# A change to a kernel

A Trainium2 kernel in Tile for eight cores. Each change is traced through the code before it is run; then its result is given, and at the end why.

## The inputs

From the reference program:

~~~python
kernel_name = 'mk_adaln_d1_jaxref_r8_829cce'
~~~

The reference program's inputs, by name, type and shape, before any split over the cores:

~~~text
L0_attn_x: bfloat16 [2, 512, 256]
L0_attn_Wq: bfloat16 [256, 256]
L0_attn_bq: bfloat16 [256]
L0_attn_Wk: bfloat16 [64, 256]
L0_attn_bk: bfloat16 [64]
L0_attn_Wv: bfloat16 [64, 256]
L0_attn_bv: bfloat16 [64]
L0_attn_Wo: bfloat16 [256, 256]
L0_attn_bo: bfloat16 [256]
L0_ffn_w_gate: bfloat16 [256, 8]
L0_ffn_w1: bfloat16 [8, 256, 1024]
L0_ffn_w2: bfloat16 [8, 1024, 256]
L0_c: bfloat16 [2, 256]
L0_wmod: bfloat16 [256, 1536]
~~~

## The kernel

This version passes the check below.

~~~python
import numpy as np
import ml_dtypes
from concourse import bass, mybir
BF = mybir.dt.bfloat16
F16 = mybir.dt.float16
F32 = mybir.dt.float32
U32 = mybir.dt.uint32
ALU = mybir.AluOpType
ACT = mybir.ActivationFunctionType
AX = mybir.AxisListType
ENG = mybir.EngineType
GROUPS = [list(range(8))]
ALL = ("core_a", "core_b", "hbm")
UNITS = [[0], [1], [2, 3], [4, 5], [6], [7]]
def input_shard_spec():
    return {
        "L0_attn_x": ("core_a", None, None),
        "L0_c": ("core_a", None),
        "L0_ffn_w1": (ALL, None, None),
        "L0_ffn_w2": (ALL, None, None),
    }
def _tables():
    inv = 1.0 / 10000.0 ** (np.arange(0, 8, 2, dtype=np.float64) / 8)
    ang = np.arange(512, dtype=np.float64)[:, None] * inv[None, :]
    c8 = np.concatenate([np.cos(ang), np.cos(ang)], -1)
    s8 = np.concatenate([-np.sin(ang), np.sin(ang)], -1)
    cs = np.concatenate([c8, s8], -1) * 8.0 ** -0.25
    kt = np.zeros((128, 65), np.float32)
    kt[:, 0:64] = cs.reshape(4, 128, 16).transpose(1, 0, 2).reshape(128, 64)
    kt[1, 64] = kt[4, 64] = -1.0
    own = np.zeros((8, 128, 28), np.float32)
    for r in range(8):
        own[r, :, 0:16] = cs[128 * (r % 4):128 * (r % 4) + 128]
        own[r, :, 16 + r] = 1.0
        own[r, :, 24 + r % 4] = 1.0
    p = np.arange(128)
    ident = np.eye(128)
    upper = (p[:, None] < p[None, :]).astype(np.float32)
    iota1 = np.broadcast_to(np.arange(1, 129), (128, 128))
    return own.reshape(1024, 28), kt, ident.astype(ml_dtypes.bfloat16), np.concatenate([upper, iota1], 1).astype(ml_dtypes.bfloat16)
def kernel(tc, ins, outs):
    nc = tc.nc
    out = outs[0]
    V, S, G, T = nc.vector, nc.scalar, nc.gpsimd, nc.tensor
    own_np, kt_np, id_np, cb_np = _tables()
    own_d = nc.inline_tensor(own_np, "own_tab")
    kt_d = nc.inline_tensor(kt_np, "rope_tab")
    id_d = nc.inline_tensor(id_np, "id_tab")
    cb_d = nc.inline_tensor(cb_np, "bf_tab")
    with tc.tile_pool(name="sb", bufs=1) as sb, tc.tile_pool(name="ps", bufs=1, space=bass.MemoryType.PSUM) as pp:
        def t(name, shape, dt=F32):
            return sb.tile(shape, dt, name=name)
        def pA(shape, dt=F32):
            return pp.tile(shape, dt, name="A", tag="A", bufs=3)
        def pB(shape, dt=F32):
            return pp.tile(shape, dt, name="B", tag="B", bufs=3)
        def pC(shape, dt=F32):
            return pp.tile(shape, dt, name="C", tag="C", bufs=1)
        def pO(shape, dt=F32):
            return pp.tile(shape, dt, name="O", tag="O", bufs=1)
        xa = t("xa", [128, 4, 256], BF)
        wkv = t("wkv", [128, 256], BF)
        wq = t("wq", [128, 2, 256], BF)
        cT = t("cT", [128, 2], BF)
        wm = t("wm", [128, 2, 1536], BF)
        ident = t("ident", [128, 128], BF)
        cb = t("cb", [128, 256], BF)
        ktab = t("ktab", [128, 65])
        owt = t("owt", [128, 28])
        xo = t("xo", [128, 256], BF)
        brow = t("brow", [1, 384], BF)
        bob = t("bob", [128, 256], BF)
        wo = t("wo", [128, 2, 256], BF)
        wg = t("wg", [128, 2, 8], BF)
        w1 = t("w1", [128, 2, 1024], BF)
        w2 = t("w2", [128, 8, 256], BF)
        x = ins["L0_attn_x"]
        nc.sync.dma_start(out=cT[:], in_=ins["L0_c"][0, :].rearrange("(k p) -> p k", p=128))
        nc.sync.dma_start(out=xa[:], in_=x[0, :, :].rearrange("(t p) f -> p t f", p=128))
        nc.sync.dma_start(out=ident[:], in_=id_d[:, :])
        nc.sync.dma_start(out=wm[:, :, 0:512], in_=ins["L0_wmod"][:, 0:512].rearrange("(k p) f -> p k f", p=128))
        nc.sync.dma_start(out=wq[:], in_=ins["L0_attn_Wq"][:, :].rearrange("(k p) f -> p k f", p=128))
        nc.sync.dma_start(out=brow[:, 0:256], in_=ins["L0_attn_bq"].rearrange("(a f) -> a f", a=1))
        nc.sync.dma_start(out=brow[:, 320:384], in_=ins["L0_attn_bv"].rearrange("(a f) -> a f", a=1))
        nc.sync.dma_start(out=ktab[:], in_=kt_d[:, :])
        nc.sync.dma_start(out=wm[:, :, 512:1536], in_=ins["L0_wmod"][:, 512:1536].rearrange("(k p) f -> p k f", p=128))
        nc.sync.dma_start(out=wo[:], in_=ins["L0_attn_Wo"][:, :].rearrange("(k p) f -> p k f", p=128))
        nc.sync.dma_start(out=wg[:], in_=ins["L0_ffn_w_gate"][:, :].rearrange("(k p) e -> p k e", p=128))
        nc.sync.dma_start(out=bob[:], in_=ins["L0_attn_bo"].rearrange("(a f) -> a f", a=1).to_broadcast([128, 256]))
        nc.sync.dma_start(out=cb[:], in_=cb_d[:, :])
        nc.sync.dma_start(out=w1[:], in_=ins["L0_ffn_w1"][0, :, :].rearrange("(k p) f -> p k f", p=128))
        nc.sync.dma_start(out=w2[:], in_=ins["L0_ffn_w2"][0, :, :].rearrange("(k p) f -> p k f", p=128))
        pidg = G.partition_id()
        upper = cb[:, 0:128]
        iota1 = cb[:, 128:256]
        sel = owt[:, 16:24]
        ones = t("ones", [128, 128], BF)
        kb = t("kb", [128, 4, 8, 32], BF)
        qb = t("qb", [128, 4, 8, 32], BF)
        kz = t("kz", [128, 8, 512], BF)
        qB = t("qB", [128, len(UNITS), 512], BF)
        m6 = t("m6", [128, 2, 2, 128], BF)
        R6 = t("R6", [128, 5, 128], BF)
        va = t("va", [128, 4, 8, 17], F16)
        b6 = t("b6", [1, 128], BF)
        mhalf = t("mhalf", [128, 4])
        tiny = t("tiny", [128, 2])
        en = t("en", [128, 2])
        sil = t("sil", [128, 2])
        shl = t("shl", [128, 2, 2], BF)
        st = t("st", [128, 4, 6])
        mv = t("mv", [128, 4, 2])
        ve = t("ve", [128, 4])
        sm = t("sm", [128, 5, 3])
        st4 = t("st4", [128, 4, 3])
        tab = t("tab", [128, 4, 16])
        tabo = t("tabo", [128, 16])
        xT = t("xT", [128, 2, 512], BF)
        xTo = t("xTo", [128, 2, 128], BF)
        mc = t("mc", [128, 2, 2])
        wT = t("wT", [128, 2, 384], BF)
        whl = t("whl", [128, 2, 2, 384], BF)
        w6h = t("w6h", [128, 384], BF)
        w6 = t("w6", [128, 384], BF)
        R6T = t("R6T", [128, 640], BF)
        k1 = t("k1", [128, 4, 8, 8])
        k2 = t("k2", [128, 4, 8, 8])
        q1 = t("q1", [128, 4, 8, 8])
        q2 = t("q2", [128, 4, 8, 8])
        qf = t("qf", [128, 256])
        v32 = t("v32", [128, 4, 64])
        qA = t("qA", [128, 2, 512], BF)
        mr = t("mr", [128, 1024])
        mr4 = mr[:].rearrange("p (a f) -> p a f", a=4)
        def mod_cols(ps, j, col):
            n = 0
            for k in range(2):
                for h in range(2):
                    T.matmul(ps[:, j:j + 1], wm[:, k, col:col + 128], shl[:, k, h:h + 1], start=(n == 0), stop=(n == 3))
                    n += 1
        gab = t("gab", [128, 2, 256])
        sgn = t("sgn", [128, 2, 256])
        r0 = t("r0", [128, 256])
        cb1 = t("cb1", [128, 256], BF)
        sbr = t("sbr", [128, 256], BF)
        woT = t("woT", [128, 2, 256], BF)
        w32 = t("w32", [128, 2, 256])
        wof = t("wof", [128, 2, 2, 256], BF)
        sc = t("sc", [128, 4])
        sbh = t("sbh", [128, 2, 2], BF)
        wgm = t("wgm", [128, 2, 8])
        wgh = t("wgh", [128, 2, 2, 8], BF)
        gcs = t("gcs", [128, 2, 8])
        wpt = pA([128, 512])
        def warm(n, c=4):
            for i in range(n):
                T.matmul(wpt[:, 0:c * 128].rearrange("p (a f) -> p a f", a=c), ones[:], ones[:].unsqueeze(1).to_broadcast([128, c, 128]), start=True, stop=True)
        def clip(a, src):
            G.tensor_scalar(sgn[:, a, :], mr4[:, src, :], 0.0, 0.5, ALU.is_ge, ALU.subtract)
            G.tensor_mul(gab[:, a, :], mr4[:, src, :], sgn[:, a, :])
            G.tensor_scalar(gab[:, a, :], gab[:, a, :], 0.125, 4.0, ALU.max, ALU.mult)
            G.tensor_mul(gab[:, a, :], gab[:, a, :], sgn[:, a, :])
        def mod_rest():
            clip(0, 0)
            for k in range(2):
                G.tensor_mul(w32[:, k, :], woT[:, k, :], gab[:, 0, :])
            G.tensor_copy(wof[:, 0, :, :], w32[:])
            G.tensor_sub(wof[:, 1, :, :], w32[:], wof[:, 0, :, :])
            G.tensor_mul(r0[:], gab[:, 0, :], bob[:])
            G.tensor_add(r0[:], r0[:], xo[:])
            G.tensor_scalar(cb1[:], mr4[:, 2, :], 1.0, None, ALU.add)
            G.tensor_copy(sbr[:], mr4[:, 1, :])
            clip(1, 3)
        with tc.manual_schedule(engines={ENG.PE, ENG.DVE, ENG.Activation, ENG.Pool}):
            V.memset(ones[:], 1.0)
            V.memset(tiny[:], 0.0)
            V.memset(m6[:].bitcast(F32), 0.0)
            V.memset(R6[:].bitcast(F32), 0.0)
            V.memset(b6[:], 0.0)
            V.memset(kb[:].bitcast(F32), 0.0)
            V.memset(b6[:, 0:3], 1.0)
            V.memset(qb[:].bitcast(F32), 0.0)
            G.dma_start(out=xo[:], in_=x[0, bass.ds((pidg % 4) * 128, 128), :])
            G.dma_start(out=owt[:], in_=own_d[bass.ds(pidg * 128, 128), :])
            G.memset(mhalf[:], -0.5)
            G.memset(kz[:, 0:4, :].bitcast(F32), 0.0)
            G.memset(kb[:, :, :, 24:25], 1.0)
            G.memset(va[:, :, :, 8:9], 1.0)
            S.activation(tiny[:], tiny[:], ACT.Exp)
            S.activation(en[:], cT[:], ACT.Exp, scale=-1.0)
            nc.scalar.dma_start(out=wkv[0:64, :], in_=ins["L0_attn_Wk"][:, :])
            nc.scalar.dma_start(out=wkv[64:128, :], in_=ins["L0_attn_Wv"][:, :])
            nc.scalar.dma_start(out=brow[:, 256:320], in_=ins["L0_attn_bk"].rearrange("(a f) -> a f", a=1))
            V.tensor_scalar(en[:], en[:], 1.0, None, ALU.add)
            V.reciprocal(en[:], en[:])
            V.tensor_mul(sil[:], cT[:], en[:])
            V.tensor_copy(shl[:, :, 0], sil[:])
            V.tensor_sub(shl[:, :, 1], sil[:], shl[:, :, 0])
            warm(6)
            warm(1, 2)
            xps = pB([128, 2, 4, 128], BF)
            for i in range(4):
                for k in range(2):
                    T.transpose(xps[:, k, i, :], xa[:, i, k * 128:(k + 1) * 128], ident[:])
            S.copy(xT[:], xps[:].rearrange("p k i q -> p k (i q)"))
            warm(1, 2)
            mps = pC([128, 4])
            for j in range(4):
                mod_cols(mps, j, j * 128)
            for i in range(4):
                V.bn_stats(st[:, i, :], xa[:, i, :])
            for i in range(4):
                V.bn_aggr(mv[:, i, :], st[:, i, :])
            V.tensor_scalar(ve[:], mv[:, :, 1], 1e-5, None, ALU.add)
            V.tensor_scalar(sm[:, 0:4, 1], mv[:, :, 0], -1.0, None, ALU.mult)
            V.tensor_copy(mc[:, 0, :], mps[:, 0:2])
            V.tensor_scalar(mc[:, 1, :], mps[:, 2:4], 1.0, None, ALU.add)
            mc6 = mc[:].rearrange("p a k -> p k a").unsqueeze(3).to_broadcast([128, 2, 2, 3])
            def m6v(h):
                return m6[:, h, :, 0:6].rearrange("p k (a r) -> p k a r", a=2)
            V.tensor_copy(m6v(0), mc6)
            V.tensor_sub(m6v(1), mc6, m6v(0))
            wps = pB([128, 2, 384], BF)
            for k in range(2):
                for q in range(2):
                    T.transpose(wps[:, k, q * 128:(q + 1) * 128], wq[:, q, k * 128:(k + 1) * 128], ident[:])
                T.transpose(wps[:, k, 256:384], wkv[:, k * 128:(k + 1) * 128], ident[:])
            ops = pO([128, 2, 128], BF)
            for k in range(2):
                T.transpose(ops[:, k, :], xo[:, k * 128:(k + 1) * 128], ident[:])
            for k in range(2):
                S.copy(wT[:, k, :], wps[:, k, :])
            S.copy(xTo[:], ops[:])
            warm(1, 2)
            w6p = pA([128, 384])
            for k in range(2):
                for h in range(2):
                    T.matmul(w6p[:], m6[:, h, k, :], wT[:, k, :], start=(h == 0 and k == 0), stop=False)
            T.matmul(w6p[:], b6[:], brow[:], start=False, stop=True)
            def whl_hi(cs):
                for k in range(2):
                    V.tensor_scalar(whl[:, 0, k, cs], wT[:, k, cs], mc[:, 1, k:k + 1], None, ALU.mult)
            def whl_lo(cs):
                for k in range(2):
                    V.scalar_tensor_tensor(whl[:, 1, k, cs], wT[:, k, cs], mc[:, 1, k:k + 1], whl[:, 0, k, cs], ALU.mult, ALU.subtract)
            ckv, cq = slice(256, 384), slice(0, 256)
            whl_hi(ckv)
            whl_lo(ckv)
            whl_hi(cq)
            G.tensor_tensor(sm[:, 0:4, 2], ve[:], mhalf[:], ALU.pow)
            G.tensor_tensor(sm[:, 0:4, 0], ve[:], sm[:, 0:4, 2], ALU.mult)
            R6v = R6[:, :, 0:6].rearrange("p t (a r) -> p t a r", a=2)
            for sl in (slice(0, 4), slice(4, 5)):
                if sl.start == 4:
                    G.tensor_tensor(st4[:], sm[:, 0:4, :], owt[:, 24:28].unsqueeze(2).to_broadcast([128, 4, 3]), ALU.mult)
                    G.tensor_tensor(st4[:, 0:2, :], st4[:, 0:2, :], st4[:, 2:4, :], ALU.add)
                    G.tensor_tensor(tab[:], ktab[:, 0:64].rearrange("p (t f) -> p t f", t=4), sm[:, 0:4, 2:3].to_broadcast([128, 4, 16]), ALU.mult)
                    G.tensor_tensor(sm[:, 4, :], st4[:, 0, :], st4[:, 1, :], ALU.add)
                G.tensor_copy(R6v[:, sl, :, 0:2], sm[:, sl, 0:2].unsqueeze(3).to_broadcast([128, sl.stop - sl.start, 2, 2]))
                G.tensor_sub(R6v[:, sl, :, 2], sm[:, sl, 0:2], R6v[:, sl, :, 0])
            G.tensor_tensor(tabo[:], owt[:, 0:16], sm[:, 4, 2:3].to_broadcast([128, 16]), ALU.mult)
            G.memset(kz[:, 4:8, :].bitcast(F32), 0.0)
            S.copy(w6h[:], w6p[:])
            V.scalar_tensor_tensor(w6[:], w6h[:], ktab[:, 64:65], w6p[:], ALU.mult, ALU.add)
            whl_lo(cq)
            rps = pC([128, 4, 128], BF)
            for i in range(4):
                T.transpose(rps[:, i, :], R6[:, i, :], ident[:])
            S.copy(R6T[:, 0:512], rps[:].rearrange("p t q -> p (t q)"))
            kvp = pB([128, 4, 128])
            qp = pB([128, 256])
            for h in range(2):
                for k in range(2):
                    for i in range(4):
                        T.matmul(kvp[:, i, :], xT[:, k, i * 128:(i + 1) * 128], whl[:, h, k, 256:384], start=(i == 0 and k == 0 and h == 0), stop=False, skip_group_check=True)
            for k in range(2):
                T.matmul(qp[:], xTo[:, k, :], whl[:, 0, k, 0:256], start=(k == 0), stop=False)
            for i in range(4):
                T.matmul(kvp[:, i, :], R6T[:, i * 128:(i + 1) * 128], w6[:, 256:384], start=False, stop=(i == 3), skip_group_check=True)
            rpo = pO([128, 128], BF)
            T.transpose(rpo[:], R6[:, 4, :], ident[:])
            S.copy(R6T[:, 512:640], rpo[:])
            for k in range(2):
                T.matmul(qp[:], xTo[:, k, :], whl[:, 1, k, 0:256], start=False, stop=False)
            T.matmul(qp[:], R6T[:, 512:640], w6[:, 0:256], start=False, stop=True)
            S.copy(qf[:], qp[:])
            wps2 = pC([128, 2, 256], BF)
            for k in range(2):
                for q in range(2):
                    T.transpose(wps2[:, k, q * 128:(q + 1) * 128], wo[:, q, k * 128:(k + 1) * 128], ident[:])
            S.copy(woT[:], wps2[:])
            rp = [pA([128, 512]), pA([128, 512])]
            def mod_rows(c):
                n = 0
                for k in range(2):
                    for h in range(2):
                        T.matmul(rp[c][:], shl[:, k, h:h + 1].to_broadcast([128, 128]), wm[:, k, 512 + c * 512:1024 + c * 512], start=(n == 0), stop=(n == 3))
                        n += 1
            mod_rows(0)
            cps = pC([128, 4])
            for j in range(4):
                mod_cols(cps, j, 768 + j * 128)
            kk = kvp[:, :, 0:64].rearrange("p t (g d) -> p t g d", g=8)
            qv = qp[:].rearrange("p (g i d) -> p i g d", g=8, i=4)
            qfv = qf[:].rearrange("p (g i d) -> p i g d", g=8, i=4)
            def ktb(a, b):
                return tab[:, :, a:b].unsqueeze(2).to_broadcast([128, 4, 8, b - a])
            def qtb(a, b):
                return tabo[:, a:b].unsqueeze(1).unsqueeze(1).to_broadcast([128, 4, 8, b - a])
            G.tensor_tensor(q2[:, :, :, 0:4], qfv[:, :, :, 4:8], qtb(8, 12), ALU.mult)
            G.tensor_tensor(q2[:, :, :, 4:8], qfv[:, :, :, 0:4], qtb(12, 16), ALU.mult)
            V.tensor_tensor(k1[:], kk, ktb(0, 8), ALU.mult)
            V.tensor_tensor(k2[:, :, :, 0:4], kk[:, :, :, 4:8], ktb(8, 12), ALU.mult)
            V.tensor_tensor(k2[:, :, :, 4:8], kk[:, :, :, 0:4], ktb(12, 16), ALU.mult)
            V.tensor_add(k1[:], k1[:], k2[:])
            V.tensor_copy(kb[:, :, :, 0:8], k1[:])
            S.copy(kb[:, :, :, 16:24], k1[:])
            V.tensor_tensor(q1[:], qv, qtb(0, 8), ALU.mult)
            V.tensor_sub(kb[:, :, :, 8:16], k1[:], kb[:, :, :, 0:8])
            h0, h1 = slice(0, 4), slice(4, 8)
            V.tensor_add(q1[:, :, h0, :], q1[:, :, h0, :], q2[:, :, h0, :])
            V.tensor_copy(qb[:, :, h0, 0:8], q1[:, :, h0, :])
            G.tensor_copy(qb[:, :, h0, 8:16], q1[:, :, h0, :])
            V.tensor_sub(qb[:, :, h0, 16:24], q1[:, :, h0, :], qb[:, :, h0, 0:8])
            G.tensor_add(q1[:, :, h1, :], q1[:, :, h1, :], q2[:, :, h1, :])
            G.tensor_copy(qb[:, :, h1, 0:8], q1[:, :, h1, :])
            G.tensor_copy(qb[:, :, h1, 8:16], q1[:, :, h1, :])
            G.tensor_sub(qb[:, :, h1, 16:24], q1[:, :, h1, :], qb[:, :, h1, 0:8])
            def k_transpose(gh):
                for i in range(4):
                    T.transpose(kps[gh][:, i, :], kb[:, i, gh * 4:gh * 4 + 4, :].rearrange("p g f -> p (g f)"), ident[:])
            def k_copy(g):
                j = g % 4
                S.copy(kz[32 * j:32 * j + 32, g, :], kps[g // 4][32 * j:32 * j + 32, :, :].rearrange("p i q -> p (i q)"))
            qps = {}
            def q_transpose(gh):
                qps[gh] = pB([128, 4, 128], BF)
                for i in range(4):
                    T.transpose(qps[gh][:, i, :], qb[:, i, gh * 4:gh * 4 + 4, :].rearrange("p g f -> p (g f)"), ident[:])
            S.copy(sc[:], cps[:])
            S.copy(mr[:, 0:512], rp[0][:])
            kps = [pC([128, 4, 128], BF), pO([128, 4, 128], BF)]
            k_transpose(0)
            mod_rows(1)
            q_transpose(0)
            k_transpose(1)
            k_copy(0)
            for i in range(4):
                S.activation(v32[:, i, :], kvp[:, i, 64:128], ACT.Copy, scale=sm[:, i, 2:3])
            S.copy(mr[:, 512:1024], rp[1][:])
            for g in (1, 2, 3):
                k_copy(g)
            for u in range(2):
                G.memset(qB[:, u, :].bitcast(F32), 0.0)
            G.tensor_copy(sbh[:, 0, :], sc[:, 0:2])
            G.tensor_scalar(sc[:, 2:4], sc[:, 2:4], 1.0, None, ALU.add)
            G.tensor_sub(sbh[:, 1, :], sc[:, 0:2], sbh[:, 0, :])
            G.tensor_tensor(wgm[:], wg[:], sc[:, 2:4].unsqueeze(2).to_broadcast([128, 2, 8]), ALU.mult)
            G.tensor_copy(wgh[:, 0, :, :], wgm[:])
            G.tensor_sub(wgh[:, 1, :, :], wgm[:], wgh[:, 0, :, :])
            V.tensor_copy(qA[:, 0, :], qps[0][:].rearrange("p i q -> p (i q)"))
            vv = v32[:].rearrange("p t (g d) -> p t g d", g=8)
            G.tensor_copy(va[:, :, :, 0:8], vv)
            G.tensor_sub(va[:, :, :, 9:17], vv, va[:, :, :, 0:8])
            G.memset(qB[:, 2:, :].bitcast(F32), 0.0)
            mod_rest()
        mx = t("mx", [128, 8, 4])
        at = t("at", [128, 8, 4, 8])
        NU = len(UNITS)
        atiles = [(u, g, i) for u, U in enumerate(UNITS) for g in U for i in range(4)]
        btiles = [(u, g, kt) for u, U in enumerate(UNITS) for g in U for kt in range(4)]
        ahl = t("ahl", [128, 2, 256], BF)
        atf = at[:].rearrange("p g i d -> p (g i d)")
        aT = t("aT", [128, 2, 2, 128], BF)
        tiles = {}
        def e_A(n):
            u, g, i = atiles[n]
            tiles["A", n] = ap = pA([128, 512])
            T.matmul(ap[:], qA[:, g // 4, i * 128:(i + 1) * 128], kz[:, g, :], start=True, stop=True)
        def e_R(n):
            u, g, i = atiles[n]
            V.tensor_reduce(mx[:, g, i:i + 1], tiles["A", n][:], AX.X, ALU.max)
        def e_N(u):
            g0, m = UNITS[u][0], len(UNITS[u])
            V.tensor_scalar(qb[:, :, g0:g0 + m, 24], mx[:, g0:g0 + m, :].rearrange("p g i -> p i g"), -1.0, None, ALU.mult)
        def e_T(u):
            g0, m = UNITS[u][0], len(UNITS[u])
            lo = 32 * (g0 % 4)
            tiles["T", u] = tp = pC([128, 4, 128], BF)
            for i in range(4):
                T.transpose(tp[lo:lo + 32 * m, i, :], qb[:, i, g0:g0 + m, :].rearrange("p g f -> p (g f)"), ident[:])
        def e_C(u):
            lo, hi = 32 * (UNITS[u][0] % 4), 32 * (UNITS[u][-1] % 4) + 32
            S.copy(qB[lo:hi, u, :], tiles["T", u][lo:hi, :, :].rearrange("p i q -> p (i q)"))
        def e_B(n):
            u, g, kt = btiles[n]
            tiles["B", n] = bp = pB([128, 512])
            T.matmul(bp[:], kz[:, g, kt * 128:(kt + 1) * 128], qB[:, u, :], start=True, stop=True)
        def e_E(n):
            u, g, kt = btiles[n]
            if kt == 0:
                tiles["P", g] = sb.tile([128, 4, 4, 128], F16, name="P", tag="P", bufs=3)
            S.activation(tiles["P", g][:, kt, :, :].rearrange("p i q -> p (i q)"), tiles["B", n][:], ACT.Exp)
        def e_P(n):
            u, g, kt = btiles[n]
            if g < 7:
                tiles["O", g] = pO([128, 4, 17])
                for i in range(4):
                    for kt in range(4):
                        T.matmul(tiles["O", g][:, i, :], tiles["P", g][:, kt, i, :], va[:, kt, g, :], start=(kt == 0), stop=(kt == 3))
                return
            if kt == 0:
                tiles["O", g] = pO([128, 4, 17])
            for i in range(4):
                T.matmul(tiles["O", g][:, i, :], tiles["P", g][:, kt, i, :], va[:, kt, g, :], start=(kt == 0 and i == 0), stop=(kt == 3 and i == 3), skip_group_check=True)
        def e_O(g):
            tiles["S", g] = sb.tile([128, 4, 17], F32, name="oS", tag="oS", bufs=8)
            S.copy(tiles["S", g][:], tiles["O", g][:])
        def e_Z(g):
            rc = sb.tile([128, 4], F32, name="rc", tag="rc", bufs=3)
            ol = sb.tile([128, 4, 8], F32, name="ol", tag="ol", bufs=3)
            if g < 7:
                oS = tiles["S", g]
                G.tensor_tensor(ol[:], oS[:, :, 0:8], oS[:, :, 9:17], ALU.add)
                V.reciprocal(rc[:], oS[:, :, 8])
                G.tensor_tensor(at[:, g, :, :], ol[:], rc[:].unsqueeze(2).to_broadcast([128, 4, 8]), ALU.mult)
            else:
                op = tiles["O", g]
                V.tensor_copy(ol[:], op[:, :, 9:17])
                V.reciprocal(rc[:], op[:, :, 8])
                V.tensor_tensor(ol[:], op[:, :, 0:8], ol[:], ALU.add)
                rcb = rc[:].unsqueeze(2).to_broadcast([128, 4, 8])
                V.tensor_tensor(at[:, g, :, :], ol[:], rcb, ALU.mult)
                V.tensor_tensor(ahl[:, 0, 224:256].rearrange("p (i d) -> p i d", i=4), ol[:], rcb, ALU.mult)
                V.tensor_sub(ahl[:, 1, 224:256], atf[:, 224:256], ahl[:, 0, 224:256])
            if g == 3 or g == 6:
                cs = slice(0, 128) if g == 3 else slice(128, 224)
                G.tensor_copy(ahl[:, 0, cs], atf[:, cs])
                G.tensor_sub(ahl[:, 1, cs], atf[:, cs], ahl[:, 0, cs])
        def e_q(_):
            q_transpose(1)
        def e_q2(_):
            V.tensor_copy(qA[:, 1, :], qps[1][:].rearrange("p i q -> p (i q)"))
        def e_K(g):
            k_copy(g)
        def e_G(_):
            tiles["G"] = gps = pC([128, 2, 8])
            n = 0
            for h in range(2):
                for k in range(2):
                    T.matmul(gps[:, 0, :], ones[:], wgh[:, h, k, :], start=(n == 0), stop=(n == 3))
                    n += 1
            n = 0
            for h in range(2):
                for k in range(2):
                    T.matmul(gps[:, 1, :], sbh[:, h, k:k + 1].to_broadcast([128, 128]), wg[:, k, :], start=(n == 0), stop=(n == 3))
                    n += 1
        def e_G2(_):
            S.copy(gcs[:], tiles["G"][:])
        def a_transpose(k):
            tiles["a", k] = tps = pC([128, 2, 128], BF)
            for h in range(2):
                T.transpose(tps[:, h, :], ahl[:, h, k * 128:(k + 1) * 128], ident[:])
        def e_a2(_):
            S.copy(aT[:, :, 0, :], tiles["a", 0][:])
        def out_proj(k):
            for h, hw in ((0, 0), (0, 1), (1, 0)):
                T.matmul(tiles["y"][:], aT[:, h, k, :], wof[:, hw, k, :], start=(k == 0 and h == 0 and hw == 0), stop=(k == 1 and h == 1))
        def e_Y(_):
            tiles["y"] = pA([128, 256])
            out_proj(0)
        tk = {}
        def task(name, eng, dur, deps, prio, fn, arg=0, take=None, free=()):
            tk[name] = [eng, dur, deps, prio, fn, arg, take, free]
        for n, (u, g, i) in enumerate(atiles):
            task(("A", n), "PE", 0.265, [("K", g)] + (["q2"] if g >= 4 else []), 1, e_A, n, take="A")
            task(("R", n), "DVE", 0.6, [("A", n)], 2, e_R, n, free=("A",))
            if n:
                tk[("A", n)][2].append(("A", n - 1))
        for u, U in enumerate(UNITS):
            last = max(n for n, a_ in enumerate(atiles) if a_[0] == u)
            task(("N", u), "DVE", 0.07, [("R", last)], 0, e_N, u)
            task(("T", u), "PE", 0.27, [("N", u)], 0, e_T, u, take="C")
            task(("C", u), "ACT", 0.45, [("T", u)], 0, e_C, u, free=("C",))
        for n, (u, g, kt) in enumerate(btiles):
            task(("B", n), "PE", 0.265, [("C", u)] + ([("B", n - 1)] if n else []), 2, e_B, n, take="B")
            task(("E", n), "ACT", 0.478, [("B", n)] + ([("E", n - 1)] if n else []), 2, e_E, n, take="P" if kt == 0 else None, free=("B",))
            if g < 7:
                if kt == 3:
                    task(("P", n), "PE", 0.44, [("E", n)], 3, e_P, n, take="O", free=("P",))
            else:
                task(("P", n), "PE", 0.115, [("E", n), "a2", ("C", NU - 1)] + ([("P", n - 1)] if kt else []), 3, e_P, n, take="O" if kt == 0 else None, free=("P",) if kt == 3 else ())
            if kt == 3:
                if g < 7:
                    task(("O", g), "ACT", 0.11, [("P", n)], 1, e_O, g, free=("O",))
                    task(("Z", g), "DVE", 0.1, [("O", g)], 3, e_Z, g)
                else:
                    task(("Z", g), "DVE", 0.45, [("P", n)], 3, e_Z, g)
        for g in range(8):
            task(("K", g), "ACT", 0.0 if g < 4 else 0.478, [], 1, e_K if g >= 4 else (lambda _: None), g, free=("O",) if g == 7 else ())
        task("q", "PE", 0.27, [("A", 3)], 1, e_q, take="B")
        task("q2", "DVE", 0.34, ["q", ("R", 5)], 1, e_q2, free=("B",))
        task("G", "PE", 0.22, ["q"], 1, e_G, take="C")
        task("G2", "ACT", 0.1, ["G"], 1, e_G2, free=("C",))
        task("a", "PE", 0.14, [("Z", 5), "G2"], 0, a_transpose, 0, take="C")
        task("a2", "ACT", 0.25, ["a"], 1, e_a2, free=("C",))
        task("y", "PE", 0.27, ["a2", ("R", 31)], 4, e_Y, take="A")
        free = {"PE": 0.0, "DVE": 0.4, "ACT": 2.0}
        slots = {"A": [0.0, 0.0, 0.0], "B": [0.0, 0.0, 0.0], "C": [0.0], "O": [], "P": [0.0, 0.0, 0.0]}
        fin_t, order, left = {}, [], dict(tk)
        while left:
            best = None
            for name, (eng, dur, deps, prio, fn, arg, take, fr) in left.items():
                if any(d not in fin_t for d in deps) or (take and not slots[take]):
                    continue
                lat = [fin_t[d] + (0.06 if tk[d][0] == eng else 0.2 if tk[d][0] == "PE" else 0.16) for d in deps]
                r = max([free[eng]] + lat + ([min(slots[take]) + 0.16] if take else []))
                key = (r if r > free[eng] + 0.13 else free[eng], prio, r)
                if best is None or key < best[0]:
                    best = (key, name, r)
            _, name, r = best
            eng, dur, deps, prio, fn, arg, take, fr = left.pop(name)
            if take:
                slots[take].remove(min(slots[take]))
            fin_t[name] = free[eng] = r + dur
            for f in fr:
                slots[f].append(r + dur)
            order.append((r, len(order), fn, arg))
        with tc.manual_schedule(engines={ENG.PE, ENG.DVE, ENG.Activation}):
            for _, _, fn, arg in order:
                fn(arg)
        a_transpose(1)
        V.tensor_copy(aT[:, :, 1, :], tiles["a", 1][:])
        out_proj(1)
        yp = tiles["y"]
        x1 = t("x1", [128, 256])
        V.tensor_tensor(x1[:], yp[:], r0[:], ALU.add)
        st2 = t("st2", [128, 6])
        mv2 = t("mv2", [128, 2])
        rs2 = t("rs2", [128, 1])
        V.bn_stats(st2[:], x1[:])
        V.bn_aggr(mv2[:], st2[:])
        V.tensor_scalar(rs2[:], mv2[:, 1:2], 1e-5, None, ALU.add)
        G.tensor_tensor(rs2[:], rs2[:], mhalf[:, 0:1], ALU.pow)
        xhl = t("xhl", [128, 2, 256], BF)
        S.copy(xhl[:, 0, :], x1[:])
        V.tensor_sub(xhl[:, 1, :], x1[:], xhl[:, 0, :])
        x1T = t("x1T", [128, 2, 2, 128], BF)
        for h in range(2):
            tps = pB([128, 2, 128], BF)
            for k in range(2):
                T.transpose(tps[:, k, :], xhl[:, h, k * 128:(k + 1) * 128], ident[:])
            (S.copy if h == 0 else V.tensor_copy)(x1T[:, h, :, :], tps[:])
        lp = pO([128, 8])
        n = 0
        for h, hw in ((0, 0), (0, 1), (1, 0)):
            for k in range(2):
                T.matmul(lp[:], x1T[:, h, k, :], wgh[:, hw, k, :], start=(n == 0), stop=(n == 5))
                n += 1
        pay = t("pay", [128, 264], BF)
        y2 = t("y2", [128, 256])
        nmean = t("nmean", [128, 1])
        lg = t("lg", [128, 8])
        m8 = t("m8", [128, 8])
        ix = t("ix", [128, 8], U32)
        ixf = t("ixf", [128, 1])
        with tc.manual_schedule(engines={ENG.DVE}):
            V.tensor_scalar(nmean[:], mv2[:, 0:1], -1.0, None, ALU.mult)
            V.tensor_tensor(y2[:], x1[:], cb1[:], ALU.mult)
            V.scalar_tensor_tensor(y2[:], cb1[:], nmean[:], y2[:], ALU.mult, ALU.add)
            V.scalar_tensor_tensor(lg[:], gcs[:, 0, :], nmean[:], lp[:], ALU.mult, ALU.add)
            V.scalar_tensor_tensor(lg[:], lg[:], rs2[:], gcs[:, 1, :], ALU.mult, ALU.add)
            V.max(m8[:], lg[:])
            V.scalar_tensor_tensor(pay[:, 0:256], y2[:], rs2[:], sbr[:], ALU.mult, ALU.add)
            V.max_index(ix[:], m8[:], lg[:])
            V.tensor_scalar(ixf[:], ix[:, 0:1], 1.0, None, ALU.add)
            V.tensor_scalar(pay[:, 256:264], iota1[:, 0:8], ixf[:], None, ALU.is_equal)
        nm = t("nm", [128, 1])
        gs = t("gs", [128, 1])
        ge = t("ge", [128, 8])
        V.tensor_scalar(nm[:], m8[:, 0:1], -1.0, None, ALU.mult)
        S.activation(ge[:], lg[:], ACT.Exp, bias=nm[:], accum_out=gs[:])
        S.activation(tiny[:], ge[:, 0:2], ACT.Gelu_apprx_tanh)
        V.reciprocal(gs[:], gs[:])
        gg = t("gg", [128, 256])
        V.tensor_scalar(gg[:], gab[:, 1, :], gs[:], None, ALU.mult)
        every = t("every", [128, 8, 264], BF)
        eo = t("eo", [128, 256], BF)
        eoa = t("eoa", [128, 8, 256], BF)
        fin = t("fin", [128, 256], BF)
        fina = t("fina", [128, 8, 256], BF)
        with tc.collective(replica_groups=GROUPS, shared_outs=[every[:], eoa[:], fina[:]], sems=3) as cc:
            s0, s1, s2 = cc.sems
            inc = cc.remote_dma_broadcast_einops(every[:], pay[:], remote_sem=s0, repeat="R p f -> S p R f")
            cc.wait_inc(s0, inc, acquire=[every[:]])
            man = tc.manual_schedule(engines={ENG.PE, ENG.DVE})
            man.__enter__()
            wpt2 = pA([128, 256])
            def warm2(n):
                for i in range(n):
                    T.matmul(wpt2[:], ones[:, 0:128], pay[:, 0:256], start=True, stop=True)
            warm2(16)
            ohs = t("ohs", [128, 8, 8])
            V.tensor_tensor(ohs[:], every[:, :, 256:264], sel.unsqueeze(1).to_broadcast([128, 8, 8]), ALU.mult)
            oh = every[:, :, 256:264]
            pos = pC([128, 8, 8])
            for r in range(7):
                nr = 7 - r
                T.matmul(pos[:, r + 1:8, :], ones[:, 0:128], every[:, r, 256:264].unsqueeze(1).to_broadcast([128, nr, 8]), start=(r == 0), stop=False, skip_group_check=True)
            T.matmul(pos[:], upper, oh, start=False, stop=True, skip_group_check=True)
            t2 = t("t2", [128, 8, 8])
            V.scalar_tensor_tensor(t2[:], pos[:], 1.0, ohs[:], ALU.add, ALU.mult)
            px = t("px", [128, 8])
            V.tensor_reduce(px[:], t2[:], AX.X, ALU.add)
            D = t("D", [128, 8, 128], BF)
            warm2(6)
            for r in range(8):
                V.tensor_scalar(D[:, r, :], iota1, px[:, r:r + 1], None, ALU.is_equal)
            t1 = t("t1", [128, 8, 8])
            V.scalar_tensor_tensor(t1[:], pos[:], 1.0, oh, ALU.add, ALU.mult)
            xdT = t("xdT", [128, 2, 128], BF)
            xd = [pA([128, 128]), pA([128, 128])]
            for r in range(8):
                for k in range(2):
                    T.matmul(xd[k][:], every[:, r, k * 128:(k + 1) * 128], D[:, r, :], start=(r == 0), stop=(r == 7))
            for k in range(2):
                (V.tensor_copy if k == 0 else S.copy)(xdT[:, k, :], xd[k][:])
            t3 = t("t3", [128, 8, 8])
            G.tensor_tensor(t3[:], t1[:].rearrange("p r e -> p e r"), sel.unsqueeze(1).to_broadcast([128, 8, 8]), ALU.mult)
            po8 = t("po8", [128, 8])
            V.tensor_reduce(po8[:], t3[:], AX.X, ALU.add)
            D2 = t("D2", [128, 8, 128], BF)
            for e in range(8):
                V.tensor_scalar(D2[:, e, :], iota1, po8[:, e:e + 1], None, ALU.is_equal)
            hT = t("hT", [128, 8, 128], BF)
            ep = pO([128, 256])
            for c in range(4):
                hp = pB([128, 2, 128])
                for f in range(2):
                    fb = c * 2 + f
                    for k in range(2):
                        T.matmul(hp[:, f, :], w1[:, k, fb * 128:(fb + 1) * 128], xdT[:, k, :], start=(k == 0), stop=(k == 1))
                S.activation(hT[:, c * 2:c * 2 + 2, :], hp[:], ACT.Gelu_apprx_tanh)
            for f in range(8):
                T.matmul(ep[:], hT[:, f, :], w2[:, f, :], start=(f == 0), stop=(f == 7))
            dps = pB([128, 8, 128], BF)
            for e in range(8):
                T.transpose(dps[:, e, :], D2[:, e, :], ident[:])
            V.tensor_copy(eo[:], ep[:])
            CW = t("CW", [128, 8, 128], BF)
            V.tensor_copy(CW[:], dps[:])
            man.__exit__(None, None, None)
            inc = cc.remote_dma_broadcast_einops(eoa[:], eo[:], remote_sem=s1, repeat="R p f -> S p R f")
            cc.wait_inc(s1, inc, acquire=[eoa[:]])
            fp = pO([128, 256])
            for e in range(8):
                T.matmul(fp[:], CW[:, e, :], eoa[:, e, :], start=(e == 0), stop=(e == 7))
            f1 = t("f1", [128, 256])
            V.tensor_tensor(f1[:], fp[:], gg[:], ALU.mult)
            V.tensor_tensor(fin[:], f1[:], x1[:], ALU.add)
            inc = cc.remote_dma_broadcast_einops(fina[:], fin[:], remote_sem=s2, repeat="R p f -> S p R f")
            cc.wait_inc(s2, inc, acquire=[fina[:]])
        nc.sync.dma_start(out=out[:, :, :].rearrange("b (t p) f -> p (b t) f", p=128), in_=fina[:])
~~~

## The check

Each version is built for the chip and then run in the instruction-level simulator with its race detector on. The run must end, and the outputs must be finite and agree with the reference within bounds. A version can fail by a data race, a semaphore race, a deadlock, NaN or inf, wrong values, a read of memory that it has not written, or a refusal by the build. The simulator fills memory that was never written with NaN and refuses most reads of bytes that still belong to an earlier tile. Tile gives a tile its slot at its first write; tiles of one tag take their slots in the order in which the code first writes them, while other ready work may be reordered; a deadlock over slots is found when the kernel is built.

## Change 1, to the kernel above

~~~diff
--- before.py
+++ after.py
@@ -12,6 +12,14 @@
 GROUPS = [list(range(8))]
 ALL = ("core_a", "core_b", "hbm")
 UNITS = [[0], [1], [2, 3], [4, 5], [6], [7]]
+C_ON_DVE = 2
+ORDER = (
+    "A0 A1 R0 A2 K1 K0 m R2 K2 K3 R1 A3 n q R3 A4 A5 R4 A6 K4 N0 R5 A7 K5 T0 K6 R7 A8 C0 w A9 K7 N1 R8 B0 T1 E0 R9 B1 A10 E1 B2 R6 B3 C1 A11 R10 E2 A12 G "
+    "R11 E3 A13 B4 g R12 A14 E4 B5 R14 A15 E5 B6 R15 B7 E6 A16 P3 N2 E7 R13 T2 O0 A17 R16 C2 A18 P7 R18 B8 O1 A19 R17 E8 A20 B9 R20 B10 E9 B11 A21 R19 E10 "
+    "A22 B12 R21 E11 A23 B13 E12 R23 A24 E13 B14 B15 N3 Z1 E14 R24 T3 A25 C3 P11 R25 E15 A26 B16 O2 R26 A27 E16 B17 B18 R27 E17 A28 B19 E18 R28 A29 B20 E19 "
+    "B21 R29 A30 E20 B22 N4 R30 E21 T4 A31 E22 C4 B23 P15 R31 E23 B24 O3 B25 N5 E24 Z3 T5 R22 B26 E25 P23 C5 E26 B27 Z2 B28 O5 E27 B29 Z5 P19 E28 B30 O4 Z0 "
+    "E29 B31 Z4 a E30 P27 b O6 E31 y Z6 P28 P29 P30 P31 Z7 "
+)
 def input_shard_spec():
     return {
         "L0_attn_x": ("core_a", None, None),
@@ -173,8 +181,8 @@
             clip(1, 3)
         with tc.manual_schedule(engines={ENG.PE, ENG.DVE, ENG.Activation, ENG.Pool}):
             V.memset(ones[:], 1.0)
+            V.memset(m6[:].bitcast(F32), 0.0)
             V.memset(tiny[:], 0.0)
-            V.memset(m6[:].bitcast(F32), 0.0)
             V.memset(R6[:].bitcast(F32), 0.0)
             V.memset(b6[:], 0.0)
             V.memset(kb[:].bitcast(F32), 0.0)
@@ -187,8 +195,8 @@
             G.memset(kb[:, :, :, 24:25], 1.0)
             G.memset(va[:, :, :, 8:9], 1.0)
             S.activation(tiny[:], tiny[:], ACT.Exp)
+            nc.scalar.dma_start(out=wkv[0:64, :], in_=ins["L0_attn_Wk"][:, :])
             S.activation(en[:], cT[:], ACT.Exp, scale=-1.0)
-            nc.scalar.dma_start(out=wkv[0:64, :], in_=ins["L0_attn_Wk"][:, :])
             nc.scalar.dma_start(out=wkv[64:128, :], in_=ins["L0_attn_Wv"][:, :])
             nc.scalar.dma_start(out=brow[:, 256:320], in_=ins["L0_attn_bk"].rearrange("(a f) -> a f", a=1))
             V.tensor_scalar(en[:], en[:], 1.0, None, ALU.add)
@@ -240,13 +248,14 @@
             def whl_hi(cs):
                 for k in range(2):
                     V.tensor_scalar(whl[:, 0, k, cs], wT[:, k, cs], mc[:, 1, k:k + 1], None, ALU.mult)
-            def whl_lo(cs):
-                for k in range(2):
+            def whl_lo(cs, ks=(0, 1)):
+                for k in ks:
                     V.scalar_tensor_tensor(whl[:, 1, k, cs], wT[:, k, cs], mc[:, 1, k:k + 1], whl[:, 0, k, cs], ALU.mult, ALU.subtract)
             ckv, cq = slice(256, 384), slice(0, 256)
             whl_hi(ckv)
             whl_lo(ckv)
             whl_hi(cq)
+            whl_lo(cq, (0,))
             G.tensor_tensor(sm[:, 0:4, 2], ve[:], mhalf[:], ALU.pow)
             G.tensor_tensor(sm[:, 0:4, 0], ve[:], sm[:, 0:4, 2], ALU.mult)
             R6v = R6[:, :, 0:6].rearrange("p t (a r) -> p t a r", a=2)
@@ -262,7 +271,7 @@
             G.memset(kz[:, 4:8, :].bitcast(F32), 0.0)
             S.copy(w6h[:], w6p[:])
             V.scalar_tensor_tensor(w6[:], w6h[:], ktab[:, 64:65], w6p[:], ALU.mult, ALU.add)
-            whl_lo(cq)
+            whl_lo(cq, (1,))
             rps = pC([128, 4, 128], BF)
             for i in range(4):
                 T.transpose(rps[:, i, :], R6[:, i, :], ident[:])
@@ -273,14 +282,14 @@
                 for k in range(2):
                     for i in range(4):
                         T.matmul(kvp[:, i, :], xT[:, k, i * 128:(i + 1) * 128], whl[:, h, k, 256:384], start=(i == 0 and k == 0 and h == 0), stop=False, skip_group_check=True)
-            for k in range(2):
-                T.matmul(qp[:], xTo[:, k, :], whl[:, 0, k, 0:256], start=(k == 0), stop=False)
             for i in range(4):
                 T.matmul(kvp[:, i, :], R6T[:, i * 128:(i + 1) * 128], w6[:, 256:384], start=False, stop=(i == 3), skip_group_check=True)
             rpo = pO([128, 128], BF)
             T.transpose(rpo[:], R6[:, 4, :], ident[:])
             S.copy(R6T[:, 512:640], rpo[:])
             for k in range(2):
+                T.matmul(qp[:], xTo[:, k, :], whl[:, 0, k, 0:256], start=(k == 0), stop=False)
+            for k in range(2):
                 T.matmul(qp[:], xTo[:, k, :], whl[:, 1, k, 0:256], start=False, stop=False)
             T.matmul(qp[:], R6T[:, 512:640], w6[:, 0:256], start=False, stop=True)
             S.copy(qf[:], qp[:])
@@ -289,7 +298,7 @@
                 for q in range(2):
                     T.transpose(wps2[:, k, q * 128:(q + 1) * 128], wo[:, q, k * 128:(k + 1) * 128], ident[:])
             S.copy(woT[:], wps2[:])
-            rp = [pA([128, 512]), pA([128, 512])]
+            rp = [pA([128, 512])]
             def mod_rows(c):
                 n = 0
                 for k in range(2):
@@ -341,15 +350,11 @@
             S.copy(mr[:, 0:512], rp[0][:])
             kps = [pC([128, 4, 128], BF), pO([128, 4, 128], BF)]
             k_transpose(0)
-            mod_rows(1)
             q_transpose(0)
             k_transpose(1)
             k_copy(0)
             for i in range(4):
                 S.activation(v32[:, i, :], kvp[:, i, 64:128], ACT.Copy, scale=sm[:, i, 2:3])
-            S.copy(mr[:, 512:1024], rp[1][:])
-            for g in (1, 2, 3):
-                k_copy(g)
             for u in range(2):
                 G.memset(qB[:, u, :].bitcast(F32), 0.0)
             G.tensor_copy(sbh[:, 0, :], sc[:, 0:2])
@@ -391,7 +396,7 @@
                 T.transpose(tp[lo:lo + 32 * m, i, :], qb[:, i, g0:g0 + m, :].rearrange("p g f -> p (g f)"), ident[:])
         def e_C(u):
             lo, hi = 32 * (UNITS[u][0] % 4), 32 * (UNITS[u][-1] % 4) + 32
-            S.copy(qB[lo:hi, u, :], tiles["T", u][lo:hi, :, :].rearrange("p i q -> p (i q)"))
+            (V.tensor_copy if u >= NU - C_ON_DVE else S.copy)(qB[lo:hi, u, :], tiles["T", u][lo:hi, :, :].rearrange("p i q -> p (i q)"))
         def e_B(n):
             u, g, kt = btiles[n]
             tiles["B", n] = bp = pB([128, 512])
@@ -437,12 +442,16 @@
                 cs = slice(0, 128) if g == 3 else slice(128, 224)
                 G.tensor_copy(ahl[:, 0, cs], atf[:, cs])
                 G.tensor_sub(ahl[:, 1, cs], atf[:, cs], ahl[:, 0, cs])
-        def e_q(_):
-            q_transpose(1)
         def e_q2(_):
             V.tensor_copy(qA[:, 1, :], qps[1][:].rearrange("p i q -> p (i q)"))
         def e_K(g):
-            k_copy(g)
+            if g:
+                k_copy(g)
+        def e_m(_):
+            rp.append(pB([128, 512]))
+            mod_rows(1)
+        def e_m2(_):
+            S.copy(mr[:, 512:1024], rp[1][:])
         def e_G(_):
             tiles["G"] = gps = pC([128, 2, 8])
             n = 0
@@ -469,66 +478,10 @@
         def e_Y(_):
             tiles["y"] = pA([128, 256])
             out_proj(0)
-        tk = {}
-        def task(name, eng, dur, deps, prio, fn, arg=0, take=None, free=()):
-            tk[name] = [eng, dur, deps, prio, fn, arg, take, free]
-        for n, (u, g, i) in enumerate(atiles):
-            task(("A", n), "PE", 0.265, [("K", g)] + (["q2"] if g >= 4 else []), 1, e_A, n, take="A")
-            task(("R", n), "DVE", 0.6, [("A", n)], 2, e_R, n, free=("A",))
-            if n:
-                tk[("A", n)][2].append(("A", n - 1))
-        for u, U in enumerate(UNITS):
-            last = max(n for n, a_ in enumerate(atiles) if a_[0] == u)
-            task(("N", u), "DVE", 0.07, [("R", last)], 0, e_N, u)
-            task(("T", u), "PE", 0.27, [("N", u)], 0, e_T, u, take="C")
-            task(("C", u), "ACT", 0.45, [("T", u)], 0, e_C, u, free=("C",))
-        for n, (u, g, kt) in enumerate(btiles):
-            task(("B", n), "PE", 0.265, [("C", u)] + ([("B", n - 1)] if n else []), 2, e_B, n, take="B")
-            task(("E", n), "ACT", 0.478, [("B", n)] + ([("E", n - 1)] if n else []), 2, e_E, n, take="P" if kt == 0 else None, free=("B",))
-            if g < 7:
-                if kt == 3:
-                    task(("P", n), "PE", 0.44, [("E", n)], 3, e_P, n, take="O", free=("P",))
-            else:
-                task(("P", n), "PE", 0.115, [("E", n), "a2", ("C", NU - 1)] + ([("P", n - 1)] if kt else []), 3, e_P, n, take="O" if kt == 0 else None, free=("P",) if kt == 3 else ())
-            if kt == 3:
-                if g < 7:
-                    task(("O", g), "ACT", 0.11, [("P", n)], 1, e_O, g, free=("O",))
-                    task(("Z", g), "DVE", 0.1, [("O", g)], 3, e_Z, g)
-                else:
-                    task(("Z", g), "DVE", 0.45, [("P", n)], 3, e_Z, g)
-        for g in range(8):
-            task(("K", g), "ACT", 0.0 if g < 4 else 0.478, [], 1, e_K if g >= 4 else (lambda _: None), g, free=("O",) if g == 7 else ())
-        task("q", "PE", 0.27, [("A", 3)], 1, e_q, take="B")
-        task("q2", "DVE", 0.34, ["q", ("R", 5)], 1, e_q2, free=("B",))
-        task("G", "PE", 0.22, ["q"], 1, e_G, take="C")
-        task("G2", "ACT", 0.1, ["G"], 1, e_G2, free=("C",))
-        task("a", "PE", 0.14, [("Z", 5), "G2"], 0, a_transpose, 0, take="C")
-        task("a2", "ACT", 0.25, ["a"], 1, e_a2, free=("C",))
-        task("y", "PE", 0.27, ["a2", ("R", 31)], 4, e_Y, take="A")
-        free = {"PE": 0.0, "DVE": 0.4, "ACT": 2.0}
-        slots = {"A": [0.0, 0.0, 0.0], "B": [0.0, 0.0, 0.0], "C": [0.0], "O": [], "P": [0.0, 0.0, 0.0]}
-        fin_t, order, left = {}, [], dict(tk)
-        while left:
-            best = None
-            for name, (eng, dur, deps, prio, fn, arg, take, fr) in left.items():
-                if any(d not in fin_t for d in deps) or (take and not slots[take]):
-                    continue
-                lat = [fin_t[d] + (0.06 if tk[d][0] == eng else 0.2 if tk[d][0] == "PE" else 0.16) for d in deps]
-                r = max([free[eng]] + lat + ([min(slots[take]) + 0.16] if take else []))
-                key = (r if r > free[eng] + 0.13 else free[eng], prio, r)
-                if best is None or key < best[0]:
-                    best = (key, name, r)
-            _, name, r = best
-            eng, dur, deps, prio, fn, arg, take, fr = left.pop(name)
-            if take:
-                slots[take].remove(min(slots[take]))
-            fin_t[name] = free[eng] = r + dur
-            for f in fr:
-                slots[f].append(r + dur)
-            order.append((r, len(order), fn, arg))
+        emit = {"A": e_A, "R": e_R, "N": e_N, "T": e_T, "C": e_C, "B": e_B, "E": e_E, "P": e_P, "O": e_O, "Z": e_Z, "K": e_K, "q": lambda _: q_transpose(1), "w": e_q2, "m": e_m, "n": e_m2, "G": e_G, "g": e_G2, "a": lambda _: a_transpose(0), "b": e_a2, "y": e_Y}
         with tc.manual_schedule(engines={ENG.PE, ENG.DVE, ENG.Activation}):
-            for _, _, fn, arg in order:
-                fn(arg)
+            for task in ORDER.split():
+                emit[task[0]](int(task[1:] or 0))
         a_transpose(1)
         V.tensor_copy(aT[:, :, 1, :], tiles["a", 1][:])
         out_proj(1)
~~~

### Trace

1. The hunks in diff order:
 - `C_ON_DVE = 2` and `ORDER`, a literal task list.
 - `V.memset(m6...)` and `V.memset(tiny...)` are swapped.
 - The first `wkv` DMA on the scalar queue moves ahead of the `en` Exp.
 - `whl_lo` gains `ks`. The low half of `cq` is split into k=0 early and k=1 late.
 - The first pair of `qp` matmuls moves after the `rpo` transpose.
 - `rp` now holds one A tile.
 - `mod_rows(1)`, the copy into `mr[:, 512:1024]` and `k_copy(1..3)` leave the first block.
 - `e_C` uses VectorE for units 4 and 5.
 - `e_q` goes; `e_K` skips only g=0; `e_m` (B tag) and `e_m2` are new.
 - The task scheduler is replaced by `ORDER` through `emit`.

2. Memset swap and DMA move: `tiny` is still memset in code before `S.activation(tiny[:], ...)`. `wkv` is first read by the `wps` transposes, well after both DMAs. Closed.

3. `whl_lo` split: k=0 needs `whl[:, 0, 0, 0:256]`, written by `whl_hi(cq)` one line above. k=1 writes before `T.matmul(qp[:], ..., whl[:, 1, k, 0:256], ...)`. Every element is produced once. Closed.

4. `qp` move: does its group still start first? `start=(k == 0)` on the hi pair precedes the lo pair and the final `R6T` matmul. `kvp` and `qp` are two live B tiles, so they are in different banks. The start flag clears only its own bank, as the Trainium skill's PSUM page says. Closed.

5. The moved `mr` write. Who writes `mr[:, 512:1024]` before its first read?
 - The writer is now `S.copy(mr[:, 512:1024], rp[1][:])` in `e_m2`, emitted as `n` in `ORDER`.
 - The readers are in `mod_rest()`, still called as the last line of the first manual block, before `ORDER` begins. `G.tensor_scalar(cb1[:], mr4[:, 2, :], 1.0, None, ALU.add)` reads columns 512 to 767. `clip(1, 3)` reads columns 768 to 1023.
 - `mr` is a single 1024-column tile, and only `S.copy(mr[:, 0:512], rp[0][:])` stands before that call in the code.
 - Dependencies follow code order, so the later write can only be ordered after these reads. It cannot feed them.
 - The tile is allocated by the first half's write, so this is a partially written tile. Its upper half holds the NaN fill.
 - `cb1` becomes NaN for all 256 columns. It feeds `y2`, then `pay[:, 0:256]`, the broadcast and the experts. Nothing rewrites `cb1`. This fault is certain on every schedule.

6. `ORDER` and slots: is there a deadlock over A?
 - First trips: A0, A1, R0, A2, R2, R1, A3, R3, A4, A5, R4, A6. At most three are live.
 - Middle: after R7, A8 and A9 the live set is {A6, A8, A9}. R8 and R9 free two before A10, and R6 comes before A11.
 - Late: A22 is held until R22, near the end. From A24 to A31 the live set is A22 plus at most two others; for example R24 comes before A25, and R30 before A31.
 - Slots come from a free pool, so these fit in three slots with no cycle.

7. Other tags.
 - B: `m` and `q` follow `qps[0]`, whose reader `qA[:, 0, :]` is earlier in code. `n` and `w` free both before B0 to B2.
 - C: `kps[0]` is read by K1 to K3 before T0. Then come T0/C0, T1/C1, G/g, T2/C2, T3/C3, T4/C4, T5/C5 and a/b, each closed before the next.
 - O: `kps[1]` is read by K4 to K7 before P3. Then P3/O0, P7/O1, P11/O2, P15/O3, P23/O5, P19/O4, P27/O6 and P28.
 - P: E12 follows P3, E16 follows P7, E20 follows P11, E24 follows P15, E28 follows P23.
 - No cycle appears.

8. Does N1 find all its maxima? Unit 1 is g=1, n=4 to 7. The list reads `R4 ... R5 ... R7 ... N1 R8 ... R6`. R6 writes `mx[:, 1, 2:3]`, while N1 reads `mx[:, 1:2, :]` earlier on the same queue. That column is unwritten, so column 24 of `qb` for i=2 is NaN. It passes through T1, C1 and B4 to the Exp. The pattern repeats:
 - N2 precedes R13 (`mx[:, 3, 1]`).
 - N3 precedes R22 (`mx[:, 5, 2]`).
 - N0 has R0 to R3 ahead of it and is sound.
 The removed scheduler made N depend only on the unit's last R, so the literal list had room for this.

9. Is `at` complete when `e_Z(3)` copies it? `e_Z(3)` copies `atf[:, 0:128]`, groups 0 to 3. The order is Z1, Z3, Z2, Z5, Z0, Z4. Groups 0 and 2 are not yet written, so `ahl` takes unwritten values there too. Z6 follows Z4 and Z5, so its slice 128:224 is sound.

10. `e_C` on VectorE: a bf16 PSUM read with an SBUF output is legal, and C4 and C5 come before B24 and B28 respectively. `qB` was zeroed on GpSimd earlier in code. Closed.

11. Ranking. Slots close, operands are legal, and Tile orders the remaining accesses, so neither a build failure nor a race is found. The earliest certain fault in code order is `mod_rest()` reading the unwritten upper half of `mr`. N1, N2, N3 and Z3 read unwritten `mx` and `at` as well. No earlier tile's data is involved, since `mr`, `mx` and `at` each have a name, and so a slot, of their own. The reads return the NaN fill, and NaN spreads to `cb1`, the attention exponent and the output. The forecast is NaN on the way. A report of the same reads as never-written memory is the near alternative.

Verdict before the run: it produces NaN or inf (chance of passing: 2 in 100).

### Result

The version read memory that it had not written, or went out of bounds.

~~~text
concourse.bass_interp.WorkerFailure: Worker process crashed during simulation: 1 (exit code 1), 2 (exit code 1), 3 (exit code 1), 4 (exit code 1), 5 (exit code 1), 6 (exit code 1), 7 (exit code 1), 8 (exit code 1)
Worker 1 raised RuntimeError: Attempt to read data for sbuf tensor mr_169 (id: 58) accessed memory that's uninitialized
(The other workers' errors are in this exception's `raised`, and on stderr.)
~~~

## Trying a fix

Step 5 found it: `mr_169` is tile `mr`, whose columns 512 to 1023 `n` fills after `mod_rest()` reads them. That call has to follow `e_m2`'s copy. Steps 8 and 9 name the same slip, so R6, R13, R22 and Z0 move ahead of their readers too.

~~~diff
--- before.py
+++ after.py
@@ -15,8 +15,8 @@
 C_ON_DVE = 2
 ORDER = (
-    "A0 A1 R0 A2 K1 K0 m R2 K2 K3 R1 A3 n q R3 A4 A5 R4 A6 K4 N0 R5 A7 K5 T0 K6 R7 A8 C0 w A9 K7 N1 R8 B0 T1 E0 R9 B1 A10 E1 B2 R6 B3 C1 A11 R10 E2 A12 G "
-    "R11 E3 A13 B4 g R12 A14 E4 B5 R14 A15 E5 B6 R15 B7 E6 A16 P3 N2 E7 R13 T2 O0 A17 R16 C2 A18 P7 R18 B8 O1 A19 R17 E8 A20 B9 R20 B10 E9 B11 A21 R19 E10 "
-    "A22 B12 R21 E11 A23 B13 E12 R23 A24 E13 B14 B15 N3 Z1 E14 R24 T3 A25 C3 P11 R25 E15 A26 B16 O2 R26 A27 E16 B17 B18 R27 E17 A28 B19 E18 R28 A29 B20 E19 "
-    "B21 R29 A30 E20 B22 N4 R30 E21 T4 A31 E22 C4 B23 P15 R31 E23 B24 O3 B25 N5 E24 Z3 T5 R22 B26 E25 P23 C5 E26 B27 Z2 B28 O5 E27 B29 Z5 P19 E28 B30 O4 Z0 "
+    "A0 A1 R0 A2 K1 K0 m R2 K2 K3 R1 A3 n q R3 A4 A5 R4 A6 K4 N0 R5 A7 K5 T0 K6 R6 R7 A8 C0 w A9 K7 N1 R8 B0 T1 E0 R9 B1 A10 E1 B2 B3 C1 A11 R10 E2 A12 G "
+    "R11 E3 A13 B4 g R12 A14 E4 B5 R13 R14 A15 E5 B6 R15 B7 E6 A16 P3 N2 E7 T2 O0 A17 R16 C2 A18 P7 R18 B8 O1 A19 R17 E8 A20 B9 R20 B10 E9 B11 A21 R19 E10 "
+    "A22 B12 R21 E11 A23 B13 E12 R22 R23 A24 E13 B14 B15 N3 Z1 E14 R24 T3 A25 C3 P11 R25 E15 A26 B16 O2 R26 A27 E16 B17 B18 R27 E17 A28 B19 E18 R28 A29 B20 E19 "
+    "B21 R29 A30 E20 B22 N4 R30 E21 T4 A31 E22 C4 B23 P15 R31 E23 B24 O3 B25 N5 E24 Z0 T5 B26 E25 P23 C5 E26 B27 Z2 B28 O5 E27 B29 Z5 P19 E28 B30 O4 Z3 "
     "E29 B31 Z4 a E30 P27 b O6 E31 y Z6 P28 P29 P30 P31 Z7 "
 )
@@ -369,5 +369,4 @@
             G.tensor_sub(va[:, :, :, 9:17], vv, va[:, :, :, 0:8])
             G.memset(qB[:, 2:, :].bitcast(F32), 0.0)
-            mod_rest()
         mx = t("mx", [128, 8, 4])
         at = t("at", [128, 8, 4, 8])
@@ -453,4 +452,5 @@
         def e_m2(_):
             S.copy(mr[:, 512:1024], rp[1][:])
+            mod_rest()
         def e_G(_):
             tiles["G"] = gps = pC([128, 2, 8])
~~~

`mod_rest()` now follows both copies into `mr` and precedes `y`, which needs `wof`. Each N follows all reductions of its unit, and Z3 follows Z0, Z1 and Z2 but precedes `a`. The earlier reductions only free A slots sooner, so three still suffice. The new risk is that Pool is scheduled automatically in the second block, though its dependencies still follow code order. A further unwritten read would show only now; the recount of the list finds none. Chance of passing: 90 in 100.

The patched version passed the check.

The run confirms the cause: with `mod_rest()` behind the copy and the five list entries placed anew, the check passes. This cures the fault; it was not run on a chip. No run tested the `ORDER` edits alone, so their need rests on the recount. The patch gives up the early place, under the manual Pool order, of work that reads only lower `mr`, such as `clip(0, 0)`; by the code, moving just the `cb1` line and `clip(1, 3)` would have kept it.

## Why change 1 failed

A read takes the writes placed before it in code, and a write emitted later cannot feed it. The rule comes from the code and the message. Before the change, `mod_rows(1)` and its copy stood ahead of `mod_rest()`, which protected both upper-half reads.

By the code, a chip would be harmed: `cb1`, and through `gab[:, 1, :]` also `gg`, would be computed from leftover SBUF bytes (not run).

The trace in hindsight. The cause was right, but the forecast manner was not: the message reports a refused uninitialized read, while NaN on the way was forecast. Step 5 found the cause; step 11 then chose NaN over the report of never-written memory that it named as the near alternative.

False words:
- Step 5, "`cb1` becomes NaN for all 256 columns", and step 11, "The reads return the NaN fill": the simulator raised RuntimeError at a read of `mr`.
- Step 11, "NaN spreads to `cb1`, the attention exponent and the output": the run stopped at the refused read, so nothing spread.
- Step 8, "column 24 of `qb` for i=2 is NaN", and step 9, "`ahl` takes unwritten values there too": such reads would likewise be refused (not run).

The second faults recount correctly: N1 precedes R6, N2 precedes R13, N3 precedes R22, and Z3 precedes Z2 and Z0. The patched version has none of them; each N follows all its unit's reductions there, and Z3 follows Z0, Z1 and Z2. The build ended, so no slot deadlock was found.

To carry over. When a write is moved from one emission block into a later one, list every reader of those bytes, helpers called at the end of the earlier block included, and check that each still comes after the write in code order. When a literal order replaces a dependency-driven one, check each consumer against all its producers, not only the last-numbered one.
